# A change to a kernel

A Trainium2 kernel in raw Bass. Each change is traced through the code before it is run; then its result is given, and at the end why.

## The inputs

From the reference program:

~~~python
kernel_name = 'mk_xattn_ffn_d1_seqx_r4_8e2e26'
~~~

The reference program's inputs, by name, type and shape:

~~~text
x: float32 [4, 512, 256]
ctx_768: float32 [4, 512, 192]
L0_xattn_Wq: float32 [256, 256]
L0_xattn_bq: float32 [256]
L0_xattn_Wk: float32 [192, 256]
L0_xattn_bk: float32 [256]
L0_xattn_Wv: float32 [192, 256]
L0_xattn_bv: float32 [256]
L0_ffn_Wr: float32 [8, 256]
L0_ffn_W1: float32 [8, 1024, 256]
L0_ffn_b1: float32 [8, 1024]
L0_ffn_W2: float32 [8, 256, 1024]
L0_ffn_b2: float32 [8, 256]
~~~

## The kernel

This version passes the check below. Parts that the changes do not touch are left out, as marked.

~~~python
import math
from contextlib import ExitStack
import concourse.bass as bass
from concourse import mybir
F32 = mybir.dt.float32
F16 = mybir.dt.float16
BF16 = mybir.dt.bfloat16
I32 = mybir.dt.int32
ALU = mybir.AluOpType
ACT = mybir.ActivationFunctionType
AX = mybir.AxisListType
P = 128
B, LQ, D = 4, 512, 256
LK, TXT = 512, 192
E, M = 8, 1024
EPS = 1e-5
LEAST = -3e38
SCALE = float(D) ** -0.5
QT = LQ // P
KT = LK // P
NT = B * QT
DC = D // P
MC = M // P
TXT2 = TXT - P
FEAT = TXT + 1
PART = [P, FEAT - P]
N = NT * P
META = 4
ROW = D + META
TR = 2 * P
REGION = TR + N
UNITS = 2 * E
RING = 4
STAGE = list(range(RING + 1)) + [(u - RING - 1) % RING for u in range(RING + 1, UNITS)]
XBUF = 3
WARM2 = 5
WARM3 = 6
MQ = MC // 4
FIRST_E = E - 1
MINI = -(-((B - 2) * LQ - FIRST_E * (P - 1)) // P)
EARLY = -(-(2 * (B - 1) * LQ - MINI * P - E * (TR - 1)) // TR)
BLOCKS = (2 * N - MINI * P - EARLY * TR + E * (P - 1)) // P
SINGLES = E - 1
PAIRS = (BLOCKS - SINGLES) // 2
LATE = PAIRS + SINGLES
SLOTS = EARLY + LATE + MINI
FIRST_LATE = MINI + EARLY
SEG = 2 * E
XB = 2
MB = 6
WARM = 14
def expert_tiles():
    pairs = list(range(EARLY + PAIRS))
    singles = list(range(EARLY + PAIRS, EARLY + LATE))
    alone = EARLY + PAIRS - SINGLES - 1
    first = list(range(EARLY + LATE, SLOTS))
    return first + pairs[:alone] + [s for both in zip(pairs[alone:-1], singles) for s in both] + pairs[-1:]
TILES = expert_tiles()
NTILES = len(TILES)
LAST = NTILES - 1
def is_pair(t):
    return TILES[t] < EARLY + PAIRS
def halves(t):
    return 2 if is_pair(t) else 1
def width(t):
    return P * halves(t)
def chunks(t):
    return MQ * 2 // halves(t)
def groups(t):
    return MC // chunks(t)
BEFORE = [sum(halves(k) for k in range(t)) for t in range(NTILES + 1)]
GROUPS = [sum(groups(k) for k in range(t)) for t in range(NTILES + 1)]
def projection_order():
    def steps(name, b, count):
        return [(name, b, k) for k in range(count)]
# ... lines 76 to 88 left out
def taken_by_vector(use):
    return use[0] in ("rank", "sum", "qb") or use[0:2] == ("v", 0)
def build(nc, x, ctxT, WqT, bq, WkT, WvB, WrT, W1T, b1, W2T, b2, rows, out):
    uses = projection_order()
    with ExitStack() as ctx:
        def psum(name, shape, dt=F32):
            return ctx.enter_context(nc.psum_tensor(name, shape, dt))
        def sem(name):
            return ctx.enter_context(nc.semaphore(name))
        def sb(name, shape, dt=F32, scope=ctx):
            return scope.enter_context(nc.sbuf_tensor(name, shape, dt))
# ... lines 100 to 104 left out
        before = sb("before", [P, P], BF16)
# ... lines 106 to 126 left out
        power = sb("power", [P, UNITS, 2], I32)
        up = sb("up", [P, UNITS, 2], I32)
        down = sb("down", [P, UNITS, 2], I32)
        undo = sb("undo", [P, E])
# ... lines 131 to 172 left out
        def sa(name, shape, dt=F32):
            return sb(name, shape, dt, attn)
        staged = sa("staged", [P, RING, DC * M])
# ... lines 176 to 196 left out
        def sm(name, shape, dt=F32):
            return sb(name, shape, dt, moe)
        gh = sm("gh", [P, 2, MC, TR], F16)
        b2_sb = sm("b2_sb", [P, E, D])
        y1 = sm("y1", [P, 2, D])
# ... lines 202 to 257 left out
        high_ready = sem("high_ready")
        low_ready = sem("low_ready")
        chain = sem("chain")
        tables_ready = sem("tables_ready")
# ... lines 262 to 266 left out
        h_full = sem("h_full")
        g_ready = sem("g_ready")
        gs_ready = sem("gs_ready")
        y_full = sem("y_full")
        y_ready = sem("y_ready")
        g_high = sem("g_high")
        y_biased = sem("y_biased")
        gated = sem("gated")
        warmed = sem("warmed")
        def bank_of(*use):
            return proj[uses[use] % 2]
        def unit_tiles(u):
            e = u // 2
            return (w1h[:, e, :], w1l[:, e, :]) if u % 2 == 0 else (w2h[:, e, :], w2l[:, e, :])
        def rows_in(t):
            return 16 * (t // XB + 1)
        def metas_in(t):
            return 16 * (t // MB + 1)
        def split_of(t, m):
            return GROUPS[t] + m // chunks(t) + 1
        block = ctx.enter_context(nc.Block())
        @block.sync
        def _(sp):
            def load_unit(u):
                earlier = [k for k in range(u) if STAGE[k] == STAGE[u]]
                if earlier:
                    sp.wait_ge(low_ready, earlier[-1] + 1)
                src = W1T[u // 2] if u % 2 == 0 else W2T[u // 2]
                c = DC if u % 2 == 0 else MC
                sp.dma_start(stages[STAGE[u]].rearrange("p (c n) -> p c n", c=c),
                             src.rearrange("(c p) n -> p c n", p=P)).then_inc(staged_in[STAGE[u]], 16)
            def load_ctx(b):
                if b >= 2:
                    sp.wait_ge(s_full, QT * (b - 1))
                sp.dma_start(ctx_sb[b % 2][:, 0, :], ctxT[b, 0:P, :]).then_inc(ctx_in[b % 2], 16)
                sp.dma_start(ctx_sb[b % 2][0:TXT2, 1, :], ctxT[b, P:TXT, :]).then_inc(ctx_in[b % 2], 16)
            def load_x(b):
                if b >= XBUF:
                    sp.wait_ge(xn2_ready, b - XBUF + 1)
                    sp.wait_ge(stored, 16 * (b - XBUF + 1))
                sp.dma_start(x_sb[b % XBUF], x[b].rearrange("(t p) d -> p t d", p=P)).then_inc(x_in[b % XBUF], 16)
# ... lines 308 to 331 left out
            def load_rows(t):
                if t >= XB:
                    sp.wait_ge(h_full, GROUPS[t - XB + 1])
                if t >= MB:
                    sp.wait_ge(added, 16 * BEFORE[t - MB + 1])
                slot, wide = TILES[t], width(t)
                first = sp.value_load(row_of[0:1, slot:slot + 1], min_val=0, max_val=E * REGION - wide)
                sp.dma_start_transpose(xT[:, t % XB, :, 0:wide],
                                       rows[bass.ds(first, wide), 0:D].bitcast(F16)).then_inc(xt_in[t % XB], 16)
                sp.dma_start(xm[:, t % MB, 0:halves(t), :],
                             rows[bass.ds(first, wide), D:ROW].rearrange("(h p) d -> p h d", p=P)).then_inc(meta_in[t % MB], 16)
            sp.wait_ge(tables_ready, 1)
            sp.wait_ge(pads_set, 16 * E)
# ... lines 345 to 352 left out
            load_rows(MINI)
            sp.wait_ge(low_ready, UNITS - 1)
            sp.dma_start(b2_sb[:], b2.partition_broadcast(P)).then_inc(b2_in, 16)
            for t in range(MINI + 1, FIRST_LATE):
                load_rows(t)
            sp.wait_ge(tables_ready, 3)
            for i in range(4):
                sp.wait_ge(sent[i], 16 * QT * 2)
            for t in range(FIRST_LATE, NTILES):
                load_rows(t)
            sp.wait_ge(spare_set, 16)
# ... lines 364 to 366 left out
        def _(pool):
# ... lines 368 to 401 left out
            def rsqrt(which, b, var, done):
                pool.wait_ge(var, b + 1)
                nc.gpsimd.tensor_tensor(rstd[:, which, b * QT:(b + 1) * QT], vare[:, which, b * QT:(b + 1) * QT],
                                        half[:, b * QT:(b + 1) * QT], ALU.pow).then_inc(done, 1)
            def second_over_first(b):
                pool.wait_ge(gap_ready, b + 1)
                nc.gpsimd.tensor_tensor(ratio[:], euler[:], gap[:], ALU.pow).then_inc(ratio_ready, 1)
            def send_rows(b, k, tiles=range(QT), paced=False):
                pool.wait_ge(gate_ready, b + 1)
                pool.wait_ge(row_split, 2 * (b + 1))
                for q in tiles:
                    landing = sent[2 * (b % 2) + q % 2]
                    ahead = (k * QT + q) // 2
                    if paced and ahead:
                        pool.wait_ge(landing, 16 * (QT * (b // 2) + ahead))
                    pool.indirect_dma_start(out=rows, out_offset=bass.IndirectOffsetOnAxis(ap=place[:, b, k, q:q + 1], axis=0),
                                            in_=send[b % 2][:, q, :], in_offset=None).then_inc(landing, 16)
            rsqrt(0, 0, ln_var, ln_rstd)
            for b in range(B):
# ... lines 421 to 440 left out
            def scatter(t):
                for r in range(halves(t)):
                    pool.wait_ge(y_ready, BEFORE[t] + r + 1)
                    if r == 0:
                        pool.wait_ge(added, 16 * (BEFORE[t] + r))
                    pool.indirect_dma_start(out=out, out_offset=bass.IndirectOffsetOnAxis(
                                                ap=xm[:, t % MB, r, META - 1:META].bitcast(I32), axis=0),
                                            in_=y2[:, t % 2, r, :], in_offset=None, compute_op=ALU.add).then_inc(added, 16)
            second_over_first(B - 1)
            pool.wait_ge(stored, 16 * (B - 1))
# ... lines 451 to 457 left out
            send_rows(B - 1, 1, range(2, QT), paced=True)
            for t in range(3, FIRST_LATE):
                scatter(t)
            pool.wait_ge(stored, 16 * B)
            for t in range(FIRST_LATE, NTILES):
                scatter(t)
        @block.tensor
        def _(pe):
# ... lines 466 to 468 left out
            def begin(use):
                n = uses[use]
                if n >= 2:
                    pe.wait_ge(proj_free[n % 2], n // 2)
                return proj[n % 2]
            def taken(use):
                pe.wait_ge(proj_free[uses[use] % 2], uses[use] // 2 + 1)
            def fold():
# ... lines 477 to 489 left out
                i.then_inc(proj_full, 1)
            def values(b, chunks=range(KT)):
                if b == 0:
                    pe.wait_ge(wv_in, 32)
                    pe.wait_ge(ones_row, 2)
                pe.wait_ge(ctx_in[b % 2], 32 * (b // 2 + 1))
                for k in chunks:
                    bank = begin(("v", b, k))
                    for t in range(2):
                        i = nc.tensor.matmul(bank[:, 0:D], ctx_sb[b % 2][0:PART[t], t, k * P:(k + 1) * P],
                                             wv_sb[0:PART[t], t, :], start=(t == 0), stop=(t == 1))
                    i.then_inc(proj_full, 1)
            def turn_rows(name, b, src):
                for c in range(DC):
                    bank = begin((name, b, c))
                    for q in range(QT):
                        i = nc.tensor.transpose(bank[:, q * P:(q + 1) * P], src[:, q, c * P:(c + 1) * P], ident[:])
                    i.then_inc(proj_full, 1)
            def turn_x(b):
                if b == 0:
                    pe.wait_ge(consts, 1)
                pe.wait_ge(xn_ready, b + 1)
                turn_rows("xt", b, xn)
            def queries(b):
                if b == 0:
                    pe.wait_ge(qb_ready, 1)
                taken(("xt", b, 0))
                taken(("xt", b, 1))
                for c in range(2):
                    bank = begin(("q", b, c))
                    for t in range(DC):
                        i = nc.tensor.matmul(bank[0:PART[c], 0:LQ], a_sb[:, t, c * P:c * P + PART[c]], normT[:, t, :],
                                             start=(t == 0), stop=(t == DC - 1))
                    i.then_inc(proj_full, 1)
            def scores(b, q):
                n = QT * b + q
                if q == 0:
                    taken(("q", b, 0))
                    taken(("q", b, 1))
                if n >= 2:
                    pe.wait_ge(p_ready, n - 1)
                for c in range(DC):
                    i = nc.tensor.matmul(s_ps[n % 2][:, 0:LK], qT[0:PART[c], c, q * P:(q + 1) * P], ctx_sb[b % 2][0:PART[c], c, :],
                                         start=(c == 0), stop=(c == DC - 1))
                i.then_inc(s_full, 1)
            def turn_probs(b, q):
                n = QT * b + q
                pe.wait_ge(p_ready, n + 1)
                if n >= 2:
                    pe.wait_ge(pt_ready, n - 1)
                for k in range(KT):
                    i = nc.tensor.transpose(t_ps[n % 2][:, k * P:(k + 1) * P], probs[:, n % 2, k * P:(k + 1) * P], ident[:])
                i.then_inc(t_full, 1)
# ... lines 543 to 554 left out
            def turn_normal(b):
                pe.wait_ge(xn2_ready, b + 1)
                turn_rows("x2t", b, xn2)
            def logits(b):
                pe.wait_ge(wr_in, 16)
                bank = begin(("logits", b, 0))
                taken(("x2t", b, 0))
                taken(("x2t", b, 1))
                for q in range(QT):
                    for c in range(DC):
                        i = nc.tensor.matmul(bank[:, q * E:(q + 1) * E], normT[:, c, q * P:(q + 1) * P],
                                             wr_sb[:, c, :], start=(c == 0), stop=(c == DC - 1))
                i.then_inc(proj_full, 1)
# ... lines 568 to 580 left out
            def add_all(e):
                if e == 0:
                    pe.wait_ge(b1q_ready, 1)
                pe.wait_ge(squared, 2 * (e + 1))
                bank = begin(("sum", e, 0))
                if e == 0:
                    nc.tensor.matmul(bank[:, 2:2 + UNITS], ones32[:], sq[:, :, 1], start=True, stop=True)
                nc.tensor.matmul(bank[:, 0:2], ones32[:], sq[:, 2 * e:2 * e + 2, 0],
                                 start=True, stop=True).then_inc(proj_full, 1)
            def keep_warm(n, bank=o_ps[0]):
                for k in range(n):
                    nc.tensor.matmul(bank[:], busy[:, 0:P], busy[:], start=True, stop=True)
# ... lines 593 to 639 left out
            def hidden(t, e, piece):
                m, part = piece // 2, piece % 2
                if piece == 0:
                    pe.wait_ge(xt_in[t % XB], rows_in(t))
                group = GROUPS[t] + m // chunks(t)
                if m % chunks(t) == 0 and part == 0 and group >= 4:
                    pe.wait_ge(g_ready, group - 3)
                to = (m % chunks(t)) * width(t)
                for k in range(part * 3, part * 3 + 3):
                    w, x_at = ((w1h, 0), (w1h, DC), (w1l, 0))[k // DC]
                    c = k % DC
                    at = c * M + m * P
                    i = nc.tensor.matmul(h_ps[group % 4][:, to:to + width(t)],
                                         w[:, bass.ds(e, 1), at:at + P].rearrange("p a n -> p (a n)"),
                                         xT[:, t % XB, x_at + c, 0:width(t)],
                                         start=(k == 0), stop=(k == 3 * DC - 1))
                if m % chunks(t) == chunks(t) - 1 and part == 1:
                    i.then_inc(h_full, 1)
            def second(t, e, r, m):
                n = BEFORE[t] + r
                if m == 0 and n >= 2:
                    pe.wait_ge(y_biased, n - 1)
                if r == 0 and m % chunks(t) == 0:
                    pe.wait_ge(gs_ready, split_of(t, m))
                parts = ((gh, w2h), (gh, w2l), (gl, w2h))
                for k, (l, w) in enumerate(parts):
                    i = nc.tensor.matmul(y_ps[n % 2][:, 0:D], l[:, t % 2, m, r * P:(r + 1) * P],
                                         w[:, bass.ds(e, 1), m * D:(m + 1) * D].rearrange("p a n -> p (a n)"),
                                         start=(m == 0 and k == 0), stop=(m == MC - 1 and k == 2))
                if m == MC - 1:
                    i.then_inc(y_full, 1)
            def expert(t):
                slot = TILES[t]
                if t == 0:
                    pe.wait_ge(tables_ready, 1)
                if t == MINI:
                    pe.wait_ge(tables_ready, 2)
                return pe.value_load(expert_of[0:1, slot:slot + 1], min_val=0, max_val=E - 1)
            def firsts(t, e, s):
                if t == 0:
                    pe.wait_ge(low_ready, 2 * FIRST_E - 1)
                if t == MINI:
                    pe.wait_ge(low_ready, UNITS - 1)
                for piece in range(2 * s * chunks(t), 2 * (s + 1) * chunks(t)):
                    hidden(t, e, piece)
            def seconds(t, e, r, s):
                if t == 0:
                    pe.wait_ge(low_ready, 2 * FIRST_E)
                if t == MINI:
                    pe.wait_ge(low_ready, UNITS)
                for m in range(s * chunks(t), (s + 1) * chunks(t)):
                    second(t, e, r, m)
            b = B - 1
# ... lines 693 to 728 left out
            for t in range(MINI, LAST - 1):
                if t + 1 == FIRST_LATE:
                    pe.wait_ge(tables_ready, 3)
                then = expert(t + 1)
# ... lines 733 to 750 left out
        def _(act):
            act.dma_start(bq_sb[:], bq).then_inc(b_in, 16)
            act.dma_start(b1_sb[:], b1).then_inc(b_in, 16)
            def take(use, out_ap, in_ap, bias=None, scale=1.0):
                n = uses[use]
                if taken_by_vector(use):
                    return
                act.wait_ge(proj_full, n + 1)
                if bias is None:
                    nc.scalar.activation(out_ap, in_ap, ACT.Copy, scale=scale).then_inc(proj_free[n % 2], 1)
                else:
                    nc.scalar.activation(out_ap, in_ap, ACT.Identity, bias=bias, scale=scale).then_inc(proj_free[n % 2], 1)
            def soft(b, q):
                n = QT * b + q
                act.wait_ge(max_ready, n + 1)
                if n >= 2:
                    act.wait_ge(t_full, n - 1)
                nc.scalar.activation(probs[:, n % 2, :], s_ps[n % 2][:, 0:LK], ACT.Exp, bias=negmax[:, n:n + 1],
                                     accum_out=rowsum[:, n:n + 1]).then_inc(p_ready, 1)
            def take_turned(b, q):
                n = QT * b + q
                act.wait_ge(t_full, n + 1)
                if n >= 2:
                    act.wait_ge(o_full, n - 1)
                nc.scalar.activation(probsT[:, n % 2, :, :].rearrange("p a b -> p (a b)"), t_ps[n % 2][:],
                                     ACT.Copy).then_inc(pt_ready, 1)
            def square(u):
                if u == UNITS - 1:
                    act.wait_ge(xn_ready, B)
                    act.wait_ge(proj_full, uses["xt", B - 1, 1] + 1)
                if u == 0:
                    act.wait_ge(consts, 1)
                act.wait_ge(staged_in[STAGE[u]], 16 * STAGE[0:u + 1].count(STAGE[u]))
                nc.scalar.activation(unit_tiles(u)[u < UNITS - 1].bitcast(BF16), stages[STAGE[u]], ACT.Square,
                                     accum_out=sq[:, u, 0:1]).then_inc(squared, 1)
            def high(u):
                if u == UNITS - 2:
                    act.wait_ge(stored, 16 * (B - 1))
                act.wait_ge(scale_ready, u // 2 + 1)
                nc.scalar.activation(unit_tiles(u)[0], stages[STAGE[u]], ACT.Copy,
                                     scale=up[:, u, 0:1].bitcast(F32)).then_inc(high_ready, 1)
            def folded():
                for c in range(DC):
                    take(("a", 0, c), a_sb[:, c, 0:FEAT], bank_of("a", 0, c)[:, 0:FEAT])
            def value(b, k):
                take(("v", b, k), v_sb[:, k, :], bank_of("v", b, k)[:, 0:D])
            def query(b, c):
                if b == 0:
                    act.wait_ge(qb_ready, 1)
                take(("q", b, c), qT[0:PART[c], c, :], bank_of("q", b, c)[0:PART[c], 0:LQ],
                     bias=qb_sb[0:PART[c], c:c + 1], scale=SCALE)
            def turned_rows(name, b):
                for c in range(DC):
                    take((name, b, c), normT[:, c, :], bank_of(name, b, c)[:])
            def store(b):
                act.wait_ge(x2_ready, QT * (b + 1))
                if b:
                    act.wait_ge(stored, 16 * b)
                act.dma_start(out[b * LQ:(b + 1) * LQ, :].rearrange("(t p) d -> p t d", p=P),
                              x_sb[b % XBUF]).then_inc(stored, 16)
            def take_logits(b):
                take(("logits", b, 0), lg[:].rearrange("p a b -> p (a b)"), bank_of("logits", b, 0)[:, 0:QT * E])
# ... lines 813 to 840 left out
            value(b + 1, 2)
            value(b + 1, 3)
            square(u + 5)
            store(b)
            for b in range(1, B - 1):
                u = QT * b
                soft(b, 0)
                turned_rows("x2t", b - 1)
                soft(b, 1)
                take_turned(b, 0)
                take_logits(b - 1)
                soft(b, 2)
                high(u)
                take_turned(b, 1)
                square(u + 2)
                turned_rows("xt", b + 1)
                high(u + 1)
                soft(b, 3)
                take_turned(b, 2)
                query(b + 1, 0)
                square(u + 3)
                query(b + 1, 1)
                take_turned(b, 3)
                square(u + 4)
                high(u + 2)
                value(b + 1, 0)
                value(b + 1, 1)
                high(u + 3)
                store(b)
                value(b + 1, 2)
                value(b + 1, 3)
                square(u + 5)
            def load_gelu():
                nc.scalar.activation(warm[:, 1:2], warm[:, 0:1], ACT.Gelu).then_inc(warmed, 1)
            def expert(t):
                slot = TILES[t]
                if t == 0:
                    act.wait_ge(down_ready, 1)
                    act.wait_ge(tables_ready, 1)
                if t == MINI:
                    act.wait_ge(tables_ready, 2)
                return act.value_load(expert_of[0:1, slot:slot + 1], min_val=0, max_val=E - 1)
            def gelu(t, s, e):
                group = GROUPS[t] + s
                if group == 0:
                    act.wait_ge(warmed, 1)
                act.wait_ge(h_full, group + 1)
                if t:
                    act.wait_ge(gs_ready, split_of(t - 1, (s + 1) * chunks(t) - 1))
                for m in range(s * chunks(t), (s + 1) * chunks(t)):
                    at = (m % chunks(t)) * width(t)
                    i = nc.scalar.activation(g[:, m, 0:width(t)], h_ps[group % 4][:, at:at + width(t)], ACT.Gelu,
                                             bias=b1_sb[:, bass.ds(e, 1), m:m + 1].rearrange("p a n -> p (a n)"),
                                             scale=down[:, bass.ds(e * 2, 1), 0:1].rearrange("p a n -> p (a n)").bitcast(F32))
                i.then_inc(g_ready, 1)
            b = B - 1
            u = QT * b
            soft(b, 0)
            soft(b, 1)
            turned_rows("x2t", b - 1)
            square(u + 2)
            take_logits(b - 1)
            take_turned(b, 0)
            soft(b, 2)
            take_turned(b, 1)
            high(u)
            take_turned(b, 2)
            soft(b, 3)
            square(u + 3)
            high(u + 1)
            take_turned(b, 3)
            high(u + 2)
            e0 = expert(0)
            e1 = expert(1)
            load_gelu()
            gelu(0, 0, e0)
            gelu(0, 1, e0)
            gelu(1, 0, e1)
            turned_rows("x2t", b)
            high(u + 3)
            store(b)
            take_logits(b)
            gelu(1, 1, e1)
            for t in range(MINI, NTILES):
                if t == FIRST_LATE:
                    act.wait_ge(tables_ready, 3)
                e = expert(t)
                for s in range(groups(t)):
                    gelu(t, s, e)
        @block.vector
        def _(dve):
            links = [0]
            at = {}
            def mark(name, ins):
                links[0] += 1
                ins.then_inc(chain, 1)
                at[name] = links[0]
            def after(name):
                dve.wait_ge(chain, at[name])
            def link(ins):
                links[0] += 1
                ins.then_inc(chain, 1)
                dve.wait_ge(chain, links[0])
            def set_out():
                dve.wait_ge(b_in, 32)
                dve.wait_ge(consts, 1)
                link(nc.vector.tensor_tensor(b1q[:], b1_sb[:], b1_sb[:], ALU.mult))
                link(nc.vector.tensor_scalar(b1q[:], b1q[:], 4.0, None, ALU.mult))
                nc.vector.tensor_reduce(sq[:].rearrange("p (e k) c -> p e k c", k=2)[:, :, 0, 1], b1q[:], AX.X,
                                        ALU.add).then_inc(b1q_ready, 1)
                nc.vector.tensor_copy(rest2[:], base[:])
                link(nc.vector.tensor_copy(nextrow[:, 0, :], base[:]))
            def query_bias():
                n = uses["qb", 0, 0]
                dve.wait_ge(proj_full, n + 1)
                nc.vector.tensor_scalar(qb_sb[:, 0:1], proj[n % 2][:, 0:1], SCALE, None, ALU.mult).then_inc(qb_ready, 1)
                nc.vector.tensor_scalar(qb_sb[0:PART[1], 1:2], proj[n % 2][0:PART[1], 1:2], SCALE, None,
                                        ALU.mult).then_inc(proj_free[n % 2], 1)
            def first_value(k):
                n = uses["v", 0, k]
                dve.wait_ge(proj_full, n + 1)
                nc.vector.tensor_copy(v_sb[:, k, :], proj[n % 2][:, 0:D]).then_inc(proj_free[n % 2], 1)
            def aggregate(which, b):
                dve.wait_ge((stats1_ready, stats2_ready)[which], QT * (b + 1))
                for q in range(QT):
                    i = nc.vector.bn_aggr(mv[:, which, QT * b + q, :], stats[:, which, QT * b + q, :])
                mark("moments", i)
            def add_eps(which, b):
                after("moments")
                tiles = slice(QT * b, QT * (b + 1))
                nc.vector.tensor_scalar(vare[:, which, tiles], mv[:, which, tiles, 1], EPS, None,
                                        ALU.add).then_inc((ln_var, ln2_var)[which], 1)
            def normal(which, b, q, dst, src):
                n = QT * b + q
                return nc.vector.tensor_scalar(dst, src, mv[:, which, n, 0:1], rstd[:, which, n:n + 1],
                                               ALU.subtract, ALU.mult)
            def ln1_moment(b, q):
                if q == 0:
                    dve.wait_ge(x_in[b % XBUF], 16 * (b // XBUF + 1))
                nc.vector.bn_stats(stats[:, 0, QT * b + q, :], x_sb[b % XBUF][:, q, :]).then_inc(stats1_ready, 1)
            def ln1_apply(b, q):
                if q == 0:
                    dve.wait_ge(ln_rstd, b + 1)
                    if b:
                        dve.wait_ge(proj_full, uses["xt", b - 1, 1] + 1)
                i = normal(0, b, q, xn[:, q, :], x_sb[b % XBUF][:, q, :])
                if q == QT - 1:
                    i.then_inc(xn_ready, 1)
            def ln2_apply(b):
                dve.wait_ge(ln2_rstd, b + 1)
                if b:
                    dve.wait_ge(proj_full, uses["x2t", b - 1, 1] + 1)
                    dve.wait_ge(row_split, 2 * b)
                for q in range(QT):
                    i = normal(1, b, q, xn2[:, q, :], x_sb[b % XBUF][:, q, :])
                i.then_inc(xn2_ready, 1)
            def halves_of(b):
                return (send[b % 2][:, :, k * (D // 2):(k + 1) * (D // 2)].bitcast(F16) for k in range(2))
            def rows_high(b):
                dve.wait_ge(xn2_ready, b + 1)
                if b >= 2:
                    for i in range(2):
                        dve.wait_ge(sent[2 * (b % 2) + i], 16 * QT * (b // 2))
                if b == 0:
                    dve.wait_ge(pads_set, 16 * E)
                    dve.wait_ge(spare_set, 16)
                high, rest = halves_of(b)
                nc.vector.tensor_copy(high, xn2[:]).then_inc(row_split, 1)
            def rows_low(b):
                dve.wait_ge(row_split, 2 * b + 1)
                high, rest = halves_of(b)
                nc.vector.tensor_tensor(rest, xn2[:], high, ALU.subtract).then_inc(row_split, 1)
            def row_max(b, q):
                n = QT * b + q
                dve.wait_ge(s_full, n + 1)
                nc.vector.tensor_reduce(negmax[:, n:n + 1], s_ps[n % 2][:, 0:LK], AX.X, ALU.max,
                                        negate=True).then_inc(max_ready, 1)
            def invert(b, q):
                n = QT * b + q
                dve.wait_ge(p_ready, n + 1)
                nc.vector.reciprocal(rowinv[:, n:n + 1], rowsum[:, n:n + 1]).then_inc(inv_ready, 1)
            def residual(b, q):
                n = QT * b + q
                dve.wait_ge(inv_ready, n + 1)
                dve.wait_ge(o_full, n + 1)
                nc.vector.scalar_tensor_tensor(out=x_sb[b % XBUF][:, q, :], in0=o_ps[n % 2][:, 0:D], scalar=rowinv[:, n:n + 1],
                                               in1=x_sb[b % XBUF][:, q, :], op0=ALU.mult, op1=ALU.add).then_inc(x2_ready, 1)
            def ln2_moment(b, q):
                n = QT * b + q
                dve.wait_ge(x2_ready, n + 1)
                nc.vector.bn_stats(stats[:, 1, n, :], x_sb[b % XBUF][:, q, :]).then_inc(stats2_ready, 1)
            def scale_bounds(e):
                n = uses["sum", e, 0]
                both = slice(2 * e, 2 * e + 2)
                sums = proj[n % 2][:, 0:2]
                dve.wait_ge(proj_full, n + 1)
# ... lines 1037 to 1042 left out
            def scale_power(e):
                n = uses["sum", e, 0]
                both = slice(2 * e, 2 * e + 2)
                dve.wait_ge(proj_free[n % 2], n // 2 + 1)
                mark("power", nc.vector.tensor_scalar(power[:, both, :], bound[:, both, :].bitcast(I32), 24, None,
                                                      ALU.logical_shift_right))
            def scale_up(e):
                both = slice(2 * e, 2 * e + 2)
                after("power")
                nc.vector.tensor_scalar(up[:, both, :], power[:, both, :], -2.0 ** 23, 205 * 2.0 ** 23, ALU.mult,
                                        ALU.add).then_inc(scale_ready, 1)
            def scales_down():
                after("power")
                nc.vector.tensor_scalar(down[:], power[:], 2.0 ** 23, 49 * 2.0 ** 23, ALU.mult, ALU.add).then_inc(down_ready, 1)
            def scales_undo():
                dve.wait_ge(down_ready, 1)
                pairs_of = down[:].bitcast(F32).rearrange("p (e k) c -> p e k c", k=2)
                nc.vector.tensor_tensor(undo[:], pairs_of[:, :, 0, 1], pairs_of[:, :, 1, 0], ALU.mult).then_inc(down_ready, 1)
            def low(u, k):
                dve.wait_ge(high_ready, u + 1)
                hi, lo = unit_tiles(u)
                n = slice(k * M, (k + 1) * M)
                i = nc.vector.scalar_tensor_tensor(out=lo[:, n], in0=stages[STAGE[u]][:, n], scalar=up[:, u, 0:1].bitcast(F32),
                                                   in1=hi[:, n], op0=ALU.mult, op1=ALU.subtract)
                if k:
                    i.then_inc(low_ready, 1)
            def wide(a):
                return a.unsqueeze(2).to_broadcast([P, QT, E])
            first_one, second_one = picks[:, 0], picks[:, 1]
            def extra(b):
                return send[b % 2][:, :, D:ROW]
            def route_top(b):
                n = uses["logits", b, 0]
                dve.wait_ge(proj_free[n % 2], n // 2 + 1)
                mark("top", nc.vector.tensor_reduce(top[:], lg[:], AX.X, ALU.max))
            def route_less(b):
                after("top")
                mark("less_top", nc.vector.tensor_tensor(less_top[:], lg[:], wide(top[:]), ALU.subtract))
            def route_first_at(b):
                after("less_top")
                mark("first_at", nc.vector.scalar_tensor_tensor(out=first_at[:], in0=less_top[:], scalar=0.0, in1=rank8[:],
                                                                op0=ALU.is_equal, op1=ALU.mult))
            def route_first8(b):
                after("first_at")
                mark("first8", nc.vector.tensor_reduce(extra(b)[:, :, 2], first_at[:], AX.X, ALU.max))
            def route_first_one(b):
                after("first8")
                mark("first_one", nc.vector.tensor_tensor(first_one, rank8[:], wide(extra(b)[:, :, 2]), ALU.is_equal))
            def route_others(b):
                after("first_one")
                mark("others", nc.vector.scalar_tensor_tensor(out=others[:], in0=first_one, scalar=LEAST,
                                                              in1=less_top[:], op0=ALU.mult, op1=ALU.add))
            def route_gap(b):
                after("others")
                nc.vector.tensor_reduce(gap[:], others[:], AX.X, ALU.max).then_inc(gap_ready, 1)
            def route_second_at(b):
                dve.wait_ge(gap_ready, b + 1)
                mark("second_at", nc.vector.tensor_tensor(second_at[:], others[:], wide(gap[:]), ALU.is_equal))
            def route_second_rank(b):
                after("second_at")
                mark("second_rank", nc.vector.tensor_tensor(second_rank[:], second_at[:], rank8[:], ALU.mult))
            def route_second8(b):
                after("second_rank")
                mark("second8", nc.vector.tensor_reduce(second8[:], second_rank[:], AX.X, ALU.max))
            def route_second_one(b):
                after("second8")
                mark("second_one", nc.vector.tensor_tensor(second_one, rank8[:], wide(second8[:]), ALU.is_equal))
            def route_chosen(b):
                after("second_one")
                nc.vector.tensor_tensor(chosen[:], first_one, second_one, ALU.add).then_inc(chosen_ready, 1)
# ... lines 1113 to 1125 left out
            def gate_sum(b):
                nc.vector.tensor_copy(extra(b)[:, :, 3].bitcast(I32), token[:, QT * b:QT * (b + 1)])
                dve.wait_ge(ratio_ready, b + 1)
                mark("exp_sum", nc.vector.tensor_scalar(exp_sum[:], ratio[:], 1.0, None, ALU.add))
            def gate_first(b):
                after("exp_sum")
                mark("gate_first", nc.vector.reciprocal(extra(b)[:, :, 0], exp_sum[:]))
            def gate_second(b):
                after("gate_first")
                nc.vector.tensor_tensor(extra(b)[:, :, 1], ratio[:], extra(b)[:, :, 0], ALU.mult)
            def place_next(b):
                n = uses["rank", b, 0]
                bank = proj[n % 2]
                dve.wait_ge(proj_full, n + 1)
                ahead = nextrow[:, b, :].unsqueeze(1).to_broadcast([P, QT, E])
                mark("next_at", nc.vector.tensor_tensor(next_at[:], bank[:, 0:QT * E].rearrange("p (q e) -> p q e", e=E),
                                                        ahead, ALU.add))
                nc.vector.tensor_tensor(nextrow[:, b + 1, :], bank[:, QT * E:QT * E + E], nextrow[:, b, :],
                                        ALU.add).then_inc(proj_free[n % 2], 1)
            def place_picks(b):
                after("next_at")
                nc.vector.tensor_tensor(place_of[:, 0], next_at[:], first_one, ALU.mult)
                mark("place_of", nc.vector.tensor_tensor(place_of[:, 1], next_at[:], second_one, ALU.mult))
            def place_sums(b):
                after("place_of")
                nc.vector.tensor_reduce(place[:, b, :, :], place_of[:], AX.X, ALU.max).then_inc(gate_ready, 1)
            def per_slot(a, n, k):
                return a.unsqueeze(2).to_broadcast([P, n, k])
            def per_part(a, n, k):
                return a.unsqueeze(1).to_broadcast([P, n, k])
            first = slice(0, FIRST_E)
            first_slots = slice(EARLY + LATE, SLOTS)
            def counted(b):
                n = uses["rank", b, 0]
                dve.wait_ge(proj_free[n % 2], n // 2 + 1)
            def first_have():
                counted(B - 3)
                mark("have", nc.vector.tensor_tensor(have[:, first], nextrow[:, B - 2, first], base[:, first], ALU.subtract))
            def first_units():
                after("have")
                mark("whole", nc.vector.tensor_scalar(whole[:, first], have[:, first], P.bit_length() - 1, None,
                                                      ALU.logical_shift_right))
            def first_float():
                after("whole")
                mark("whole_f", nc.vector.tensor_copy(whole_f[:, first], whole[:, first]))
            def first_scan():
                after("whole_f")
                mark("last_whole", nc.vector.tensor_tensor_scan(last_whole[:, first], whole_f[:, first], none[:, first], 0.0,
                                                                ALU.add, ALU.add))
            def first_begin():
                after("last_whole")
                nc.vector.tensor_tensor(early_hot[:, 0:MINI, first], per_slot(slot_no[:, 0:MINI], MINI, FIRST_E),
                                        per_part(last_whole[:, first], MINI, FIRST_E), ALU.is_ge)
                mark("first_whole", nc.vector.tensor_tensor(first_whole[:, first], last_whole[:, first], whole_f[:, first],
                                                            ALU.subtract))
            def first_expert():
                after("first_whole")
                nc.vector.tensor_scalar(left[:, first], first_whole[:, first], -1.0, float(MINI), ALU.mult, ALU.add)
                nc.vector.scalar_tensor_tensor(out=start_row[:, first], in0=first_whole[:, first], scalar=-float(P),
                                               in1=base[:, first], op0=ALU.mult, op1=ALU.add)
                mark("early_expert", nc.vector.tensor_reduce(early_expert[:, 0:MINI], early_hot[:, 0:MINI, first], AX.X, ALU.add))
            def first_hot():
                after("early_expert")
                nc.vector.scalar_tensor_tensor(out=took[:, first], in0=left[:, first], scalar=0.0, in1=whole_f[:, first],
                                               op0=ALU.max, op1=ALU.min)
                nc.vector.tensor_copy(expert_of[:, first_slots], early_expert[:, 0:MINI])
                nc.vector.tensor_scalar(rank_of[:, first_slots], early_expert[:, 0:MINI], -1.0, float(E), ALU.mult, ALU.add)
                mark("early_hot", nc.vector.tensor_tensor(early_hot[:, 0:MINI, first],
                                                          per_slot(early_expert[:, 0:MINI], MINI, FIRST_E),
                                                          per_part(expert_no[:, first], MINI, FIRST_E), ALU.is_equal))
            def first_rows():
                after("early_hot")
                nc.vector.scalar_tensor_tensor(out=rest2[:, first], in0=took[:, first], scalar=float(P), in1=base[:, first],
                                               op0=ALU.mult, op1=ALU.add)
                mark("early_row", nc.vector.tensor_tensor(early_row[:, 0:MINI, first], early_hot[:, 0:MINI, first],
                                                          per_part(start_row[:, first], MINI, FIRST_E), ALU.mult))
            def first_at_row():
                after("early_row")
                mark("early_at", nc.vector.tensor_reduce(early_at[:, 0:MINI], early_row[:, 0:MINI, first], AX.X, ALU.add))
            def first_done():
                after("early_at")
                nc.vector.scalar_tensor_tensor(out=row_of[:, first_slots], in0=slot_no[:, 0:MINI], scalar=float(P),
                                               in1=early_at[:, 0:MINI], op0=ALU.mult, op1=ALU.add).then_inc(tables_ready, 1)
            def early_have():
                counted(B - 2)
                after("early_row")
                mark("have", nc.vector.tensor_tensor(have[:], nextrow[:, B - 1, :], rest2[:], ALU.subtract))
            def early_units():
                after("have")
                mark("whole", nc.vector.tensor_scalar(whole[:], have[:], TR.bit_length() - 1, None, ALU.logical_shift_right))
            def early_float():
                after("whole")
                mark("whole_f", nc.vector.tensor_copy(whole_f[:], whole[:]))
            def early_scan():
                after("whole_f")
                mark("last_whole", nc.vector.tensor_tensor_scan(last_whole[:], whole_f[:], none[:, 0:E], 0.0, ALU.add, ALU.add))
            def early_begin():
                after("last_whole")
                nc.vector.tensor_tensor(early_hot[:], per_slot(slot_no[:], EARLY, E), per_part(last_whole[:], EARLY, E), ALU.is_ge)
                mark("first_whole", nc.vector.tensor_tensor(first_whole[:], last_whole[:], whole_f[:], ALU.subtract))
            def early_experts():
                after("first_whole")
                nc.vector.tensor_scalar(left[:], first_whole[:], -1.0, float(EARLY), ALU.mult, ALU.add)
                nc.vector.scalar_tensor_tensor(out=start_row[:], in0=first_whole[:], scalar=-float(TR), in1=rest2[:],
                                               op0=ALU.mult, op1=ALU.add)
                mark("early_expert", nc.vector.tensor_reduce(early_expert[:], early_hot[:], AX.X, ALU.add))
            def early_hots():
                after("early_expert")
                nc.vector.scalar_tensor_tensor(out=took[:], in0=left[:], scalar=0.0, in1=whole_f[:], op0=ALU.max, op1=ALU.min)
                nc.vector.tensor_copy(expert_of[:, 0:EARLY], early_expert[:])
                nc.vector.tensor_scalar(rank_of[:, 0:EARLY], early_expert[:], -1.0, float(E), ALU.mult, ALU.add)
                mark("early_hot", nc.vector.tensor_tensor(early_hot[:], per_slot(early_expert[:], EARLY, E),
                                                          per_part(expert_no[:], EARLY, E), ALU.is_equal))
            def early_rows():
                after("early_hot")
                nc.vector.scalar_tensor_tensor(out=rest[:], in0=took[:], scalar=float(TR), in1=rest2[:], op0=ALU.mult, op1=ALU.add)
                mark("early_row", nc.vector.tensor_tensor(early_row[:], early_hot[:], per_part(start_row[:], EARLY, E), ALU.mult))
            def early_ats():
                after("early_row")
                mark("early_at", nc.vector.tensor_reduce(early_at[:], early_row[:], AX.X, ALU.add))
            def early_done():
                after("early_at")
                nc.vector.tensor_tensor(row_of[:, 0:EARLY], early_at[:], slot_row[:], ALU.add).then_inc(tables_ready, 1)
            def late_table():
                end = nextrow[:, B, :]
                link(nc.vector.scalar_tensor_tensor(out=have[:], in0=end, scalar=float(P - 1), in1=rest[:],
                                                    op0=ALU.add, op1=ALU.subtract))
                nc.vector.tensor_scalar(units[:], have[:], P.bit_length() - 1, None, ALU.logical_shift_right)
                link(nc.vector.tensor_scalar(pairs[:], have[:], P.bit_length(), None, ALU.logical_shift_right))
                nc.vector.tensor_copy(odd[:], units[:])
                link(nc.vector.tensor_scalar(lens[:, 0:E], pairs[:], 2.0, None, ALU.mult))
                nc.vector.tensor_reduce(pair_sum[:], lens[:, 0:E], AX.X, ALU.add)
                link(nc.vector.tensor_tensor(lens[:, E:SEG], odd[:], lens[:, 0:E], ALU.subtract))
                nc.vector.tensor_scalar(pair_sum[:], pair_sum[:], 0.5, None, ALU.mult)
                link(nc.vector.tensor_tensor_scan(last_seg[:], lens[:], none[:], 0.0, ALU.add, ALU.add))
                link(nc.vector.tensor_tensor(first_seg[:], last_seg[:], lens[:], ALU.subtract))
# ... lines 1262 to 1268 left out
                nc.vector.scalar_tensor_tensor(out=seg_row[:, E:SEG], in0=odd[:], scalar=float(P), in1=rest[:],
                                               op0=ALU.mult, op1=ALU.add)
                link(nc.vector.tensor_scalar(late_seg[:], late_seg[:], float(SEG - 1), None, ALU.min))
            def late_rows():
                end = nextrow[:, B, :]
# ... lines 1274 to 1289 left out
            def ln1_moments(b):
                for q in range(QT):
                    ln1_moment(b, q)
                aggregate(0, b)
                add_eps(0, b)
            def ln1_applied(b):
                for q in range(QT):
                    ln1_apply(b, q)
# ... lines 1298 to 1358 left out
                scale_up(2 * b)
                route_top(b - 1)
                low(u - 1, 1)
                route_less(b - 1)
                ln1_apply(b + 1, 0)
                ln1_apply(b + 1, 1)
                route_first_at(b - 1)
                ln1_apply(b + 1, 2)
                route_first8(b - 1)
                ln1_apply(b + 1, 3)
                route_first_one(b - 1)
                route_others(b - 1)
                low(u, 0)
                route_gap(b - 1)
                row_max(b, 3)
                invert(b, 1)
                invert(b, 2)
                route_second_at(b - 1)
                low(u, 1)
                residual(b, 0)
                route_second_rank(b - 1)
                rows_low(b - 1)
                route_second8(b - 1)
                residual(b, 1)
                route_second_one(b - 1)
                low(u + 1, 0)
                route_chosen(b - 1)
                ln2_moment(b, 0)
                gate_sum(b - 1)
                low(u + 1, 1)
                gate_first(b - 1)
                place_next(b - 1)
                ln2_moment(b, 1)
                gate_second(b - 1)
                place_picks(b - 1)
                place_sums(b - 1)
                invert(b, 3)
                scale_bounds(2 * b + 1)
                scale_power(2 * b + 1)
                scale_up(2 * b + 1)
                residual(b, 2)
                ln2_moment(b, 2)
                residual(b, 3)
                ln2_moment(b, 3)
                aggregate(1, b)
                add_eps(1, b)
                low(u + 2, 0)
                low(u + 2, 1)
                ln2_apply(b)
            def split(t, s, e):
                if t == 0:
                    dve.wait_ge(low_ready, 2 * FIRST_E)
                dve.wait_ge(g_ready, GROUPS[t] + s + 1)
                m, n = slice(s * chunks(t), (s + 1) * chunks(t)), slice(0, width(t))
                by = up[:, bass.ds(e * 2, 1), 1:2].rearrange("p a n -> p (a n)").bitcast(F32)
                nc.vector.tensor_scalar(gh[:, t % 2, m, n], g[:, m, n], by, None, ALU.mult).then_inc(g_high, 1)
                dve.wait_ge(g_high, GROUPS[t] + s + 1)
                nc.vector.scalar_tensor_tensor(out=gl[:, t % 2, m, n], in0=g[:, m, n], scalar=by, in1=gh[:, t % 2, m, n],
                                               op0=ALU.mult, op1=ALU.subtract).then_inc(gs_ready, 1)
            def gate(t):
                dve.wait_ge(meta_in[t % MB], metas_in(t))
                slot, n = TILES[t], slice(0, halves(t))
                rank = rank_of[:, slot:slot + 1]
                first, second, choice = (xm[:, t % MB, n, c] for c in range(3))
                nc.vector.scalar_tensor_tensor(out=gates[:, 0, n], in0=choice, scalar=rank, in1=first,
                                               op0=ALU.is_equal, op1=ALU.mult)
                link(nc.vector.scalar_tensor_tensor(out=gates[:, 1, n], in0=choice, scalar=rank, in1=second,
                                                    op0=ALU.not_equal, op1=ALU.mult))
                link(nc.vector.tensor_tensor(gates[:, 2, n], gates[:, 0, n], gates[:, 1, n], ALU.add))
                nc.vector.scalar_tensor_tensor(out=gates[:, 3, n], in0=lane[:, n], scalar=again[:, slot:slot + 1],
                                               in1=gates[:, 2, n], op0=ALU.is_ge, op1=ALU.mult).then_inc(gated, 1)
            def result(t, r, e):
                if t == 0:
                    dve.wait_ge(b2_in, 16)
                    dve.wait_ge(down_ready, 2)
                    dve.wait_ge(low_ready, UNITS)
                if t >= 2 and r == 0:
                    dve.wait_ge(added, 16 * BEFORE[t - 1])
                if r == 0:
                    dve.wait_ge(gated, t + 1)
                dve.wait_ge(y_full, BEFORE[t] + r + 1)
                nc.vector.scalar_tensor_tensor(out=y1[:, r, :], in0=y_ps[(BEFORE[t] + r) % 2][:, 0:D], scalar=undo[:, bass.ds(e, 1)],
                                               in1=b2_sb[:, bass.ds(e, 1), :].rearrange("p a n -> p (a n)"),
                                               op0=ALU.mult, op1=ALU.add).then_inc(y_biased, 1)
                dve.wait_ge(y_biased, BEFORE[t] + r + 1)
                nc.vector.tensor_scalar(y2[:, t % 2, r, :], y1[:, r, :], gates[:, 3, r:r + 1], None,
                                        ALU.mult).then_inc(y_ready, 1)
            def expert(t):
                slot = TILES[t]
                if t == 0:
                    dve.wait_ge(tables_ready, 1)
                if t == MINI:
                    dve.wait_ge(tables_ready, 2)
                return dve.value_load(expert_of[0:1, slot:slot + 1], min_val=0, max_val=E - 1)
            b = B - 1
            u = QT * b
            first_have()
            row_max(b, 0)
            first_units()
            row_max(b, 1)
            first_float()
            low(u - 1, 0)
            low(u - 1, 1)
            first_scan()
            scale_bounds(2 * b)
            row_max(b, 2)
            first_begin()
            rows_high(b - 1)
            first_expert()
            route_top(b - 1)
            scale_power(2 * b)
# ... lines 1470 to 1567 left out
            for t in range(MINI, LAST - 1):
                if t > MINI:
                    result(t - 1, halves(t - 1) - 1, before)
                if t + 1 == FIRST_LATE:
                    dve.wait_ge(tables_ready, 3)
                then = expert(t + 1)
# ... lines 1574 to 1594 left out
def kernel(x, ctx_768, L0_xattn_Wq, L0_xattn_bq, L0_xattn_Wk, L0_xattn_bk, L0_xattn_Wv, L0_xattn_bv,
# ... lines 1596 to 1599 left out
    def lay(a, *axes):
        a = np.asarray(a)
        return np.ascontiguousarray(a.transpose(*axes) if axes else a)
    arrays = {
# ... lines 1604 to 1606 left out
        "bq": lay(np.asarray(L0_xattn_bq).reshape(DC, P), 1, 0),
        "WkT": lay(np.concatenate([np.asarray(L0_xattn_Wk), np.asarray(L0_xattn_bk)[None]]), 1, 0),
        "WvB": lay(np.concatenate([np.asarray(L0_xattn_Wv), np.asarray(L0_xattn_bv)[None]])),
        "WrT": lay(L0_ffn_Wr, 1, 0),
        "W1T": lay(L0_ffn_W1, 0, 2, 1),
# ... lines 1612 to 1616 left out
    args = [nc.dram_tensor(n, a.shape, mybir.dt.from_np(a.dtype), kind="ExternalInput").ap() for n, a in arrays.items()]
    out = nc.dram_tensor("out", (N + TR, D), F32, kind="ExternalOutput").ap()
    rows = nc.dram_tensor("rows", (E * REGION, ROW), F32).ap()
# ... lines 1620 to 1623 left out
~~~

## The check

Each version is built for the chip and then run in the instruction-level simulator with its race detector on. The run must end, and the outputs must be finite and agree with the reference within bounds. A version can fail by a data race, a semaphore race, a deadlock, NaN or inf, wrong values, a read of memory that it has not written, or a refusal by the build. The simulator fills memory that was never written with NaN and refuses most reads of bytes that still belong to an earlier tile.

## Change 1, to the kernel above

~~~diff
--- before.py
+++ after.py
@@ -893,6 +893,11 @@
                                              bias=b1_sb[:, bass.ds(e, 1), m:m + 1].rearrange("p a n -> p (a n)"),
                                              scale=down[:, bass.ds(e * 2, 1), 0:1].rearrange("p a n -> p (a n)").bitcast(F32))
                 i.then_inc(g_ready, 1)
+                if t < FIRST_LATE:
+                    act.wait_ge(g_ready, group + 1)
+                    m, n = slice(s * chunks(t), (s + 1) * chunks(t)), slice(0, width(t))
+                    by = up[:, bass.ds(e * 2, 1), 1:2].rearrange("p a n -> p (a n)").bitcast(F32)
+                    nc.scalar.activation(gh[:, t % 2, m, n], g[:, m, n], ACT.Copy, scale=by).then_inc(g_high, 1)
             b = B - 1
             u = QT * b
             soft(b, 0)
@@ -1411,7 +1416,8 @@
                 dve.wait_ge(g_ready, GROUPS[t] + s + 1)
                 m, n = slice(s * chunks(t), (s + 1) * chunks(t)), slice(0, width(t))
                 by = up[:, bass.ds(e * 2, 1), 1:2].rearrange("p a n -> p (a n)").bitcast(F32)
-                nc.vector.tensor_scalar(gh[:, t % 2, m, n], g[:, m, n], by, None, ALU.mult).then_inc(g_high, 1)
+                if t >= FIRST_LATE:
+                    nc.vector.tensor_scalar(gh[:, t % 2, m, n], g[:, m, n], by, None, ALU.mult).then_inc(g_high, 1)
                 dve.wait_ge(g_high, GROUPS[t] + s + 1)
                 nc.vector.scalar_tensor_tensor(out=gl[:, t % 2, m, n], in0=g[:, m, n], scalar=by, in1=gh[:, t % 2, m, n],
                                                op0=ALU.mult, op1=ALU.subtract).then_inc(gs_ready, 1)
~~~

### Trace

1. Hunk 1, ACT `gelu`: for `t < FIRST_LATE` it adds a wait on `g_ready`, then an activation Copy reading `g` and `up[:, 2e, 1]`, writing `gh[:, t % 2, m, n]`, incrementing `g_high`. Hunk 2, DVE `split`: its `gh` write and `g_high` increment now run only for `t >= FIRST_LATE`. The wait on `g_high` and the `gl` write stay.

2. Numbers: MINI = ceil(135/128) = 2, EARLY = ceil(776/256) = 4, FIRST_LATE = 6. Tiles 0 and 1 are single (2 groups of 4 chunks); tiles 2 to 5 are pairs (4 groups of 2). GROUPS is 0, 2, 4, 8, 12, 16, 20.

3. Can `g_high` be met by the wrong increment? ACT gives 1 to 20. For group 0 DVE waits for 1, for group 9 for 10, for group 19 for 20. DVE's own first increment at t=6 follows its wait for 20, and its next wait is 21. Each value has one producer, so neither a mixture nor a missing increment arises.

4. Are the operands legal? ACT reads and writes SBUF here, with `[P, chunks, width]` patterns on both sides. A per-partition pointer scale is what the Trainium skill's ScalarE page allows, and `high` has the same Copy form. The rounding to F16 stays consistent because `gl` subtracts the stored `gh`.

5. Is `up` written before ACT reads it for a runtime expert? In the last batch u = 12, and `high(u + 2)` is `high(14)`, which waits for `scale_ready` 8. All eight `scale_up` calls have completed before `gelu(0, 0, e0)`. The read of `g` follows `act.wait_ge(g_ready, group + 1)`, with group 0 needing 1 and group 19 needing 20. Both inputs are settled.

6. Does ACT overwrite `gh` of tile t-2 under a reader? For t=2, s=0, `gs_ready` must reach `split_of(1, 1)` = 3, so DVE has finished its reads for tile 0. PE's reads for tile 0 must precede the matmul that raises `h_full` to 5; matmuls complete in program order, but the exact interleaving of `seconds` and `firsts` is in left-out lines. For t=5 the same question concerns tile 3. No fault can be asserted there.

7. What occupied `gh`'s bytes before tile 0? `gh` is the first tensor shown under `moe`, after `def sm`; `staged` is the first under `attn`, after `def sa`. The separate scopes suggest reuse of one region; the scope openings are left out. `gh` takes 2·8·256·2 = 8192 bytes per partition. One slot of `staged` takes 2·1024·4 = 8192 bytes, so with a shared base `gh` covers slot 0 exactly.

8. Who uses slot 0 last? STAGE is 0,1,2,3,4, then (u-5)%4: units 5, 9 and 13 take 0; 14 takes 1, 15 takes 2. The last reader is `low(13, k)` on DVE, and its k=1 call brings `low_ready` to 14. The old writer was guarded for precisely this value: `if t == 0: dve.wait_ge(low_ready, 2 * FIRST_E)`, with 2·7 = 14. The fit of count, size and slot supports the overlay.

9. Does the new ACT write get that guard indirectly? Before it, `expert(0)` waits for `down_ready` 1 and `tables_ready` 1, and `gelu(0, 0)` waits for `warmed` 1 and `h_full` 1. PE's `firsts(0)` waits only for `low_ready, 2 * FIRST_E - 1` = 13, which covers `low(12)` and stops one unit short. `high(13)` is ACT's own earlier work. The unit 15 load on slot 2 waits for `low_ready` 12, so `square(15)` brings no 14. `scales_down` and `first_done` depend on the chain and on tables, not on `low(13)`; their position beside it is left out. Even a later position would give issue order on DVE without a completion edge of `low(13)`.

10. Following group 0: PE may start after 13, ACT evaluates Gelu, and then writes `gh[:, 0, 0:4, 0:128]` in the first half of slot 0. DVE may still be reading `stages[0]` for `low(13, 0)` or `low(13, 1)`. The retained DVE wait for 14 now comes before `gl` only. Tile 1 is better placed, since `gelu(1, 0)` waits for `gs_ready` 1, which follows that DVE wait.

11. Could ACT and DVE wait on each other? ACT's tile 0 write needs nothing from `split(0)`, and DVE's wait for `g_high` follows earlier DVE work. No cycle is visible.

12. The leading fault is the unguarded first `gh` write against the `low(13)` read of staging slot 0. It would be met before any wrong `w2l` value is compared. The remaining doubt is the unseen scope layout and DVE order. The forecast is a data race in SBUF.

Verdict before the run: it fails with a data race (chance of passing: 19 in 100).

### Result

The version failed with a data race.

~~~text
RaceCondition: Single-core race (core 0)
WRITE(gh) without proper synchronization with prior op READ(staged) which is DVE instruction #304, but this WRITE is only synchronized with DVE instructions through #298.
Prior Instruction I-10804 : DVE TensorScalarPtr wait:S[high_ready]>=14 out=[dt.float16@w2l_set+12288:[[16384, 128], [1, 1024]]] in=[dt.float32@staged_set:[[8192, 128], [1, 1024]], dt.float32@up_set+26:[[32, 128], [1, 1]], dt.float16@w2h_set+12288:[[16384, 128], [1, 1024]]] op0=AluOpType.mult reverse0=False op1=AluOpType.subtract reverse1=False apply_transpose=False is_tensor_scalar_addr=False is_scalar_tensor_tensor=True is_tensor_tensor_scan=False negate_second_output=False 
Current Instruction I-8309 : ACT Activation out=[dt.float16@gh_set:[[4096, 128], [256, 4], [1, 128]]] in=[dt.float32@g_set:[[2048, 128], [256, 4], [1, 128]], 0, dt.float32@up_set:R[Activation_tmp_8307][[32, 128], [1, 1]], 0] func=ActivationFunctionType.Copy  update:S[g_high]++1
~~~

## Trying a fix

Steps 8 to 10 found this fault. ACT I-8309 is the tile 0 write of `gh`; DVE #304, I-10804, is `low(13, 0)` reading `staged` after `high_ready` 14. ACT must wait for `low_ready` 14 itself. Step 6's open `gh` reuse gets a `y_full` wait too.

~~~diff
--- before.py
+++ after.py
@@ -896,4 +896,8 @@
                 if t < FIRST_LATE:
                     act.wait_ge(g_ready, group + 1)
+                    if group == 0:
+                        act.wait_ge(low_ready, 2 * FIRST_E)
+                    if t >= 2 and s == 0:
+                        act.wait_ge(y_full, BEFORE[t - 1])
                     m, n = slice(s * chunks(t), (s + 1) * chunks(t)), slice(0, width(t))
                     by = up[:, bass.ds(e * 2, 1), 1:2].rearrange("p a n -> p (a n)").bitcast(F32)
~~~

The count 14 comes from `low(13, 1)`, so both reads of slot 0 end before ACT writes `gh`. Its input `high(13)` precedes `gelu(0, 0, e0)` on ACT, and DVE must already reach 14 before `split(0, 0)`, so no new cycle appears. For later tiles `y_full` covers the matmuls of tile t-2 and earlier. A deadlock would need left-out PE lines to delay those matmuls behind later Gelu groups, which is unlikely; another hidden overlay is the remaining risk. Chance of passing: 86 in 100.

The patched version passed the check.

The run confirms that the two waits bring neither a race nor a deadlock; the patched version was not run on a chip. The `low_ready` wait cures the fault. The `y_full` wait answers a doubt about left-out PE lines; its need is not proven. ACT still makes the `gh` writes that the change gave it.

## Why change 1 failed

The deciding rule is the checker's: a write over bytes of an earlier tensor must be ordered after the last read of those bytes. The Trainium skill's architecture page likewise calls unsynchronised access by two engines a real hazard. Before the change DVE wrote `gh` itself, after `dve.wait_ge(low_ready, 2 * FIRST_E)`. On a chip, an early write could spoil expert 6's `w2l`; that was not run.

The trace in hindsight. Step 9 decided it, by comparing 13 with 14.

Step 9 is false in "Even a later position would give issue order on DVE without a completion edge": the message counts DVE cumulatively, "through #298", so a semaphore from a DVE instruction after the read would have covered it.

Steps 7 and 8 rested on left-out scope openings and a size match; the message settles that `gh` overlaps `staged`, though not that their bases are equal. Step 6 left PE's `gh` reads open on unseen lines. The patched version orders ACT after them by `y_full`, so its pass does not show whether they were already ordered.

To carry over. When a tensor's first write moves to another engine and its bytes reuse an earlier scope's buffer, check that the new write is ordered, directly or through other waits, after the last reader there; a guard left on the old engine orders it only if the new write also waits for something that follows that guard, and a wait one unit short does not order it.
